# A change to a kernel

A Trainium2 kernel in raw Bass. Each change is traced through the code before it is run; then its result is given, and at the end why.

## The inputs

From the reference program:

~~~python
kernel_name = 'mk_conv_seq_d2_conv_nchw256_8379a1'
_drawn_inputs = setup_inputs
def setup_inputs(seed: int = 0):
    np.random.seed(seed)
    _w = jnp.asarray
    def _rec_inputs():
        import jax
        import jax.numpy as jnp
        _gk = jax.random.key(seed)
        x = -0.0002928 + 1 * jax.random.normal(jax.random.fold_in(_gk, 1), (4, 256, 64, 64), jnp.float32)
        return x
    x = _rec_inputs()
    def _L0_conv_setup():
        import jax, jax.numpy as jnp
        import numpy as np
        from jax import lax
        B, C, H, W = (4, 256, 64, 64)
        DN = ('NCHW', 'OIHW', 'NCHW')
        key = jax.random.key(seed)
        k1, k2, k3, k4, k5 = jax.random.split(key, 5)
        x = jax.random.normal(k1, (B, C, H, W), dtype=jnp.float32)
        w1 = jax.random.normal(k2, (128, C, 7, 7), dtype=jnp.float32) * 0.02
        b1 = jax.random.normal(k3, (128,), dtype=jnp.float32) * 0.02
        w2 = jax.random.normal(k4, (49, 128, 1, 1), dtype=jnp.float32) * 0.02
        b2 = jax.random.normal(k5, (49,), dtype=jnp.float32) * 0.02
        return {'x': x, 'w1': w1, 'b1': b1, 'w2': w2, 'b2': b2}
    _L0_conv_all = _L0_conv_setup()
    _L0_conv_in = {k: v for k, v in _L0_conv_all.items() if k in ('w1', 'b1', 'w2', 'b2', )}
    del _L0_conv_all
    def _L1_conv_setup():
        import jax, jax.numpy as jnp
        import numpy as np
        LN_EPS = 1e-05
        key = jax.random.key(seed)
        k0, k1, k2, k3, k4 = jax.random.split(key, 5)
        B_, F_, H_, T_ = (8, 256, 64, 512)
        S = 32
        x = jax.random.normal(k0, (B_, F_, H_, T_), dtype=jnp.float32)
        A = 0.1 * jax.random.normal(k1, (S, S), dtype=jnp.float32)
        Bvec = 0.1 * jax.random.normal(k2, (S,), dtype=jnp.float32)
        Cmat = 0.1 * jax.random.normal(k3, (S, F_), dtype=jnp.float32)
        D = 0.1 * jax.random.normal(k4, (F_,), dtype=jnp.float32)
        ln_w = jnp.ones((F_,), dtype=jnp.float32)
        ln_b = jnp.zeros((F_,), dtype=jnp.float32)
        return {'x': x, 'A': A, 'Bvec': Bvec, 'Cmat': Cmat, 'D': D, 'ln_w': ln_w, 'ln_b': ln_b}
    _L1_conv_all = _L1_conv_setup()
    _L1_conv_in = {k: v for k, v in _L1_conv_all.items() if k in ('A', 'Bvec', 'Cmat', 'D', 'ln_w', 'ln_b', )}
    del _L1_conv_all
    return {
        "x": x,
        "L0_conv_w1": _L0_conv_in["w1"],
        "L0_conv_b1": _L0_conv_in["b1"],
        "L0_conv_w2": _L0_conv_in["w2"],
        "L0_conv_b2": _L0_conv_in["b2"],
        "L1_conv_A": _L1_conv_in["A"],
        "L1_conv_Bvec": _L1_conv_in["Bvec"],
        "L1_conv_Cmat": _L1_conv_in["Cmat"],
        "L1_conv_D": _L1_conv_in["D"],
        "L1_conv_ln_w": _L1_conv_in["ln_w"],
        "L1_conv_ln_b": _L1_conv_in["ln_b"],
    }
def setup_inputs(seed=0):
    import zlib
    import numpy as np
    out = dict(_drawn_inputs(seed))
    spreads = {'L1_conv_ln_w': (1.0, 0.2), 'L1_conv_ln_b': (0.0, 0.1)}
    factors = {'L0_conv_b1': 8.0, 'L0_conv_b2': 3.067}
    for name, (base, spread) in spreads.items():
        noise = np.random.default_rng([zlib.crc32(name.encode()), seed]).standard_normal(out[name].shape)
        drawn = base * np.exp(spread * noise) if base else spread * noise
        out[name] = jnp.asarray(drawn.astype(out[name].dtype))
    for name, factor in factors.items():
        out[name] = (out[name] * factor).astype(out[name].dtype)
    return out
~~~

## The kernel

This version passes the check below. Parts that the changes do not touch are left out, as marked.

~~~python
from contextlib import ExitStack
import concourse.bass as bass
from concourse import mybir
F32 = mybir.dt.float32
F16 = mybir.dt.float16
U32 = mybir.dt.uint32
ALU = mybir.AluOpType
ACT = mybir.ActivationFunctionType
AX = mybir.AxisListType.X
ABSMAX = bass.bass_isa.ReduceOp.absmax
P = 128
BATCH, CH, HEIGHT, WIDTH = 4, 256, 64, 64
HALVES = CH // P
# ... lines 14 to 18 left out
ROWS, COLS = HEIGHT // 2, WIDTH // 2
# ... lines 20 to 23 left out
TILES = 2 * (ROWS // 4)
TROWS, TCOLS = 8, 16
XROWS, XTILES = ROWS // TROWS, COLS // TCOLS
STAGES = XROWS * XTILES
BROWS = TROWS + 2 * PAD
BCOLS = TCOLS + PAD
BANK = 512
LO = 64
# ... lines 32 to 34 left out
SEL_AT = K7 * TCOLS + TCOLS - 1
SEL_STEP = SEL_AT + (K7 - 1) * TCOLS + K7
SEL_WIDTH = (len(SEL_TAPS) - 1) * SEL_STEP + 2 * SEL_AT + (K7 - 1) * TCOLS + K7
SEL_DONE = 2 * len(SEL_TAPS) + 1
SPREAD = tuple(((c, None), (c + 1, None)) for c in range(0, TCOLS, 2))
# ... lines 40 to 43 left out
WIN = ROWS // 4
# ... lines 45 to 66 left out
SETS = 13
# ... lines 68 to 70 left out
STREAMS = {"A0": (0, 32, 0), "A1": (64, 96, 0), "A2": (0, 32, 1), "B0": (32, 64, 0), "B1": (32, 48, 1)}
# ... lines 72 to 77 left out
TILE = 32
# ... lines 79 to 94 left out
def conv_seq_kernel(nc, x, w1, b1, w2, b2, A, Bvec, Cmat, D, ln_w, ln_b, out):
    with ExitStack() as ctx:
        def sb(name, shape, dt=F32):
            return ctx.enter_context(nc.sbuf_tensor(name, shape, dt))
        def sem(name):
            return ctx.enter_context(nc.semaphore(name))
        xv = x.rearrange("b (h p) (r e) w -> b e h p r w", p=P, e=2)
        ov = out.rearrange("b (h p) (r e) w -> b e h p r w", p=P, e=2)
        id32 = sb("id32", [P, P])
        id16 = sb("id16", [P, P], F16)
        sel = sb("sel", [P, SEL_WIDTH], F16)
        ones = sb("ones", [P, P])
        eps = sb("eps", [P, 1])
        mask = sb("mask", [P, 1])
        W = sb("W", [P, SETS, BLOCK_STEPS, 2 * REL], F16)
        bias = sb("bias", [P, 1])
        winv = sb("winv", [P, 1])
        yc = sb("yc", [P, HALVES, WIDTH])
        dcol = sb("dcol", [P, HALVES])
        lnw = sb("lnw", [P, HALVES])
        lnb = sb("lnb", [P, HALVES])
        raw0 = sb("raw0", [P, HALVES, PROWS, WIDTH])
        R = [sb(f"R{i}", [P, BUFFER_WINS[i], HALVES, WIDTH]) for i in range(6)]
        V = [sb(f"V{i}", [P, 2, 2, WIN + 1, HALVES, COLS], F16) for i in range(RING)]
        Z = sb("Z", [P, 2, WIN, 4, COLS])
        ev = sb("ev", [P, BANK])
        amx = sb("amx", [P, 2, HALVES])
        aall = sb("aall", [P, 2, HALVES])
        sc = sb("sc", [P, 2, 8])
        with ExitStack() as early:
            def tmp(name, shape, dt=F32):
                return early.enter_context(nc.sbuf_tensor(name, shape, dt))
            def ptmp(name, shape):
                return early.enter_context(nc.psum_tensor(name, shape, F32))
# ... lines 129 to 136 left out
            b2row = tmp("b2row", [1, TAPS])
            gmax = tmp("gmax", [P, HALVES * GROUPS])
            tops = tmp("tops", [P, HALVES + 1])
            mrow = tmp("mrow", [HALVES + 1, 1])
            mdiag = tmp("mdiag", [HALVES + 1, HALVES + 1])
            wsc = tmp("wsc", [P, 10])
            powA = tmp("powA", [STATE, 2, 2, STATE])
            states = tmp("states", [STATE, WIDTH])
            cm = tmp("cm", [STATE, CH])
            pst = ptmp("pst", [P, 2, BANK])
# ... lines 147 to 153 stand in the diff
        xs = sb("xs", [P, HALVES * TROWS * 2 * TCOLS])
        band = sb("band", [P, 2, 2 * XROWS, BROWS, 2 * BCOLS], F16)
        tg = sb("tg", [P, HALVES, 16, WIDTH])
        o = sb("o", [P, 2, HALVES, 16, WIDTH])
        chs = sb("chs", [P, 2 * BANK])
        ds = sb("ds", [P, HALVES])
        E = chs[:, 0:16 * TAPS].rearrange("p (i k) -> p i k", k=TAPS)
        raw = (raw0, raw1)
# ... lines 162 to 167 stand in the diff
        wk = ctx.enter_context(nc.psum_tensor("wk", [P, 2, BANK], F32))
        ms16 = ms[:].bitcast(F16)
        cv16 = cv[:].bitcast(F16)
        last_banks = [wk[:, 0, :], wk[:, 1, :]] + [cv[:, i, :] for i in range(4)]
        spread_out = lambda m, s: spread_bank(m, s)[:, 0:2 * XROWS * BROWS * 4].rearrange(
            "p (n e c) -> p n e c", e=2, c=2)
        edge_out = lambda m, s: spread_bank(m, s)[:, 0:2 * XROWS * BROWS * len(SPREAD[s])].rearrange(
            "p (n c) -> p n c", c=len(SPREAD[s]))
        def band_step(low, s):
            rows = band[:, low].rearrange("p n r x -> p (n r) x")
            if s < TCOLS // 2:
                return rows.rearrange("p n (y z) -> p n y z", z=2)[:, :, s:s + 12:11, :]
            first = TCOLS if s == TCOLS // 2 else TCOLS + len(SPREAD[s - 1])
            return rows[:, :, first:first + len(SPREAD[s])]
        sum_of_step = lambda m, s: (spread_out if s < TCOLS // 2 else edge_out)(m, s)
        spread_bank = lambda m, r: last_banks[r % 6] if m == LAST else wk[:, r % 2, :]
        apply_bank = lambda m, y: last_banks[(0, 1, 4, 5, 2, 3, 0, 1)[y]] if m == LAST else wk[:, y % 2, :]
# ... lines 185 to 196 left out
        w_high, w_low = sem("w_high"), sem("w_low")
# ... lines 198 to 201 left out
        xs_in = [sem("tile_rows_in_0"), sem("tile_rows_in_1"), sem("tile_rows_in_2")]
# ... lines 203 to 210 left out
        y_done, xs_made, t_made = sem("y_done"), sem("xs_made"), sem("t_made")
# ... lines 212 to 215 left out
        ln_done, rstd, normed, affine = sem("ln_done"), sem("rstd"), sem("normed"), sem("affine_done")
        o_free = sem("out_dma")
# ... lines 218 to 222 left out
        xt_done, xt_high, xt_low = sem("x_turned"), sem("x_turned_high"), sem("x_turned_low")
# ... lines 224 to 236 left out
        def v_array(n, a, low):
            return slot(n, a)[:, low, :, 0:ARRAY_WINS[a]].rearrange("p w t h c -> p w t (h c)")
        def v_flat(n, a, low):
            return slot(n, a)[:, low, :, 0:ARRAY_WINS[a]].rearrange("p w t h c -> p w (t h c)")
# ... lines 241 to 245 left out
        def comp_row(h, row):
            i = next(i for i, rows in enumerate(COMP_GROUPS) if row in rows)
# ... lines 248 to 250 left out
        GN = P * K7
        products = lambda h, i: (unused[:, 4096:4096 + GROUPS * GN], w1raw[:, 0, 0:GROUPS * GN])[h][:, i * GN:i * GN + GN]
        quarter = lambda t, i, h: t[:, i // 2, h, 8 * (i % 2):8 * (i % 2) + 8, :].rearrange("p r w -> p (r w)")
        square_of = lambda i, h: R[i][:].rearrange("p t h w -> p (t h w)")[:, h * BANK:(h + 1) * BANK]
        applied_scale = lambda n: 6 + n // 2 % 2
        column = lambda a: a.rearrange("(p o) -> p o", o=1)
        block = ctx.enter_context(nc.Block())
        @block.sync
        def _(sp):
# ... lines 260 to 273 stand in the diff
                             w1.rearrange("m (h c) a b -> h m (c a b)", h=HALVES)[h]).then_inc(s_w1[h], 16)
                sp.dma_start(raw0[:, h, PAD:PAD + ROWS, :], xv[0, 0, h]).then_inc(first_in[h], 16)
            sp.wait_ge(s_comp, HALVES * GROUPS)
            sp.wait_ge(s_gmax, HALVES * GROUPS)
            for g in range(3):
                for h in range(HALVES):
# ... lines 280 to 290 stand in the diff
                    sp.dma_start(ov[BATCH - 1, 1, h, :, 8 * i:8 * i + 8, :],
                                 o[:, i // 2, h, 8 * (i % 2):8 * (i % 2) + 8, :]).then_inc(o_free, 16)
            sp.wait_ge(o_free, 64 * UNITS + 16 * HALVES * QUARTERS)
        @block.gpsimd
        def _(pool):
            def amax(n, par):
                pool.wait_ge(amax_part, 2 * n + 2)
                nc.gpsimd.partition_all_reduce(aall[:, par, :], amx[:, par, :], P, ABSMAX).then_inc(amax_all, 1)
            def difference(buffer, par, j):
# ... lines 300 to 339 left out
            def border(rows):
                for r in (0, PAD + ROWS):
                    nc.gpsimd.memset(rows[:, :, r:r + PAD, :], 0.0).then_inc(s_border, 1)
            def constants():
                for n, t in enumerate((id32, id16)):
# ... lines 345 to 351 left out
            def selections():
                nc.gpsimd.memset(sel[:, :], 0.0).then_inc(s_sel, 1)
                for n, base in enumerate((0, -LO)):
                    pool.wait_ge(s_sel, len(SEL_TAPS) * n + 1)
                    for s, (v0, v1) in enumerate(SEL_TAPS):
                        at = s * SEL_STEP + SEL_AT
                        v = sel[:, at:at + K7 * TCOLS].rearrange("p (u c) -> p u c", u=K7)[:, :, v0:v1]
# ... lines 359 to 394 left out
        def _(pe):
            def startup_read():
                pe.wait_ge(s_wcp, HALVES * ROW_COPIES)
                pe.wait_ge(s_u, HALVES * ROW_SUMS)
            def conv(n, first, last, cold=False):
                for d in range(first, last):
                    b, s = d // DSTEPS, 2 * (d % DSTEPS)
                    if d % DSTEPS == 0:
                        pe.wait_ge(vlo, ARRAYS * n + BLOCK_ARRAYS[b])
                        if cold:
                            pe.wait_ge(w_low, 2 * BLOCK_PARTS[b])
                        if cold and b == 0:
# ... lines 407 to 416 left out
                    for g, t, kind, later in ROUNDS:
                        total, a, ws, t0 = BLOCKS[b][g]
                        k0, k1, low = STREAMS[kind]
# ... lines 420 to 422 left out
                        to = cv[TILE * t:TILE * t + k1 - k0, bank_of(n)[total], :]
                        ins = pe.matmul(to.rearrange("p (w t c) -> p w t c", w=2, c=COLS)[:, :, :, c0:c1],
                                        W[:, ws, h * K7 + v, k0:k1],
                                        slot(n, a)[:, low, :, t0:t0 + WIN, h, c0 + v - PAD:c1 + v - PAD],
                                        skip_group_check=True, tile_position=(0, TILE * t),
                                        start=(b == SUM_FIRST[total] and s == 0 and (g, t) not in begun),
                                        stop=(b == SUM_LAST[total] and s == BLOCK_STEPS - 2 and not left[g, t]))
                        begun.add((g, t))
                    if d % DSTEPS == DSTEPS - 1:
                        ins.then_inc(conv_done, 1)
            ROUNDS_LEFT = {(g, t): sum(1 for r in ROUNDS if r[:2] == (g, t)) for g in (X, Y) for t in range(4)}
# ... lines 434 to 440 stand in the diff
                    ins = pe.transpose(wk[:, t // 4, (t % 4) * P:(t % 4 + 1) * P],
                                       Z[:, w, t].rearrange("p k c -> p (k c)"), id32[:, :])
                ins.then_inc(lt_ready, 1)
            def turn_attention(m, g):
                pe.wait_ge(soft, SOFT * m + SOFT)
                pe.wait_ge(normed, 4 * m + 4)
                for t in range(4):
                    for w in range(2):
                        c = w * 4 * P + t * P
                        ins = pe.transpose(ms16[:, g, c:c + P], HL[:, w * WIN + 4 * g + t, :], id16[:, :])
                ins.then_inc(ht_ready, 1)
            def spread(m, r):
# ... lines 453 to 457 left out
                for k, (c, edge) in enumerate(SPREAD[r]):
                    v = 3 - c if c < PAD else c - 6 if c > TCOLS - PAD - 1 else 0
                    for row in range(BROWS):
                        f = v * SEL_STEP + (BROWS - 1 - row) * TCOLS + BCOLS - 1 - c
                        last = row + TROWS * (XROWS - 1) + 1
                        if edge is None:
                            to = sum_of_step(m, r).rearrange("p (w j r) e c -> p w j r e c", w=2, j=XROWS)[:, :, :, row, :, k]
                            attention = AT[:, :, row:last:TROWS, c:c + TCOLS + 1:TCOLS]
                        else:
                            to = sum_of_step(m, r).rearrange("p (w j r) c -> p w j r c", w=2, j=XROWS)[:, :, :, row, k]
                            attention = AT[:, :, row:last:TROWS, c + TCOLS * edge]
                        ins = pe.matmul(to, sel[:, f:f + P], attention, start=True, stop=True)
                ins.then_inc(sel_done, 1)
            def apply(m, y):
# ... lines 472 to 477 stand in the diff
                    pe.wait_ge(xs_made, 8 * m + y - 1)
                begin = True
                out_rows = apply_bank(m, y).rearrange("p (r c) -> p r c", c=COLS)
                last = (XROWS // 2 if q == 0 else XROWS - 1, XTILES - 1)
                for j in range(XROWS):
                    r0, r1 = max(TROWS * j - PAD, 16 * q), min(TROWS * j + TROWS + PAD, 16 * q + 16)
                    if r0 >= r1:
                        continue
# ... lines 486 to 492 stand in the diff
                            begin = False
                ins.then_inc(y_done, 1)
            def sums_of_columns():
                for e in range(2):
                    ins = pe.matmul(ms[LO * e:LO * e + LO, 0, :], ones[:, 0:LO], chs[:, e * BANK:(e + 1) * BANK],
                                    tile_position=(0, LO * e), skip_group_check=True, start=True, stop=True)
                return ins
            def mean(m, q):
                pe.wait_ge(os_made, 2 * m + q + 1)
                if q:
                    pe.wait_ge(normed, 4 * m + 6)
                sums_of_columns().then_inc(mean_done, 1)
            def variance(m, q):
# ... lines 506 to 526 stand in the diff
                if m:
                    variance(m - 1, 1)
                turn_logits(m, 0)
                conv(n, 3, 5)
                turn_logits(m, 1)
                conv(n, 5, 19)
                turn_attention(m, 0)
                turn_attention(m, 1)
                conv(n, 19, 21)
# ... lines 536 to 548 left out
                spread(m, 9)
                conv(n, 27, 30)
                apply(m, 0)
                apply(m, 1)
                apply(m, 2)
                apply(m, 3)
                apply(m, 4)
                apply(m, 5)
                conv(n, 30, 33)
# ... lines 558 to 576 stand in the diff
                pe.matmul(pst[0:STATE, 0, 0:n], powA[:, j % 2, 1, :], states[:, 0:n], start=True, stop=True)
                pe.matmul(pst[0:STATE, 0, 64:96], powA[:, j % 2, 1, :], powA[:, j % 2, 0, :], start=True, stop=True)
                pe.matmul(pst[0:STATE, 0, 128:160], powA[:, j % 2, 0, :], powA[:, j % 2, 1, :],
                          start=True, stop=True).then_inc(s_pow, 1)
            def product(g):
                h, i = g // GROUPS, g % GROUPS
                if i == 0:
                    pe.wait_ge(s_w2s, 4)
                    pe.wait_ge(s_w1[h], 16)
                w1h = w1raw[:, h, :].rearrange("m (c t) -> m c t", t=TAPS)
                for a in range(CHUNKS):
                    if g:
                        pe.wait_ge(s_pcopy, CHUNKS * (g - 1) + a + 1)
                    for e, u in enumerate(COMP_GROUPS[i]):
                        ins = pe.matmul(pprod[LO * e:LO * e + LO, a, 0:LO * K7].rearrange("p (c v) -> p c v", v=K7),
                                        w2t[:, :], w1h[:, LO * a:LO * a + LO, u * K7:u * K7 + K7],
                                        tile_position=(0, LO * e), skip_group_check=True, start=True, stop=True)
                    ins.then_inc(s_prod, 1)
            def composite(g):
# ... lines 596 to 601 left out
                for v in range(K7):
                    last = pe.transpose(pcomp[:, g % 2, v * P:v * P + k],
                                        products(h, i)[0:k, :].rearrange("p (c v) -> p v c", v=K7)[:, v, :],
                                        id32[0:k, 0:k])
                last.then_inc(s_comp, 1)
            def turn_w2():
                pe.wait_ge(s_ident, 2)
                pe.wait_ge(s_w2, 16)
                pe.transpose(pst[:, 1, 0:TAPS], w2raw[:, :], id32[0:TAPS, 0:TAPS]).then_inc(s_w2t, 1)
            def turn_a():
                pe.wait_ge(s_scan_in, 48)
                pe.transpose(pst[0:STATE, 0, 0:STATE], powA[:, 0, 0, :], id32[0:STATE, 0:STATE]).then_inc(s_at, 1)
            def turn_maxima():
                pe.wait_ge(amax_part, 2)
                pe.wait_ge(s_gmax, HALVES * GROUPS + 1)
                pe.transpose(pst[0:HALVES + 1, 1, XM:XM + P], tops[:, :], id32[:, :]).then_inc(s_xturn, 1)
# ... lines 618 to 628 left out
            def scan_outputs():
                pe.wait_ge(s_powc, 3 * SCAN_STEPS + 1)
                for h in range(HALVES):
                    last = pe.matmul(pst[:, 0, h * WIDTH:(h + 1) * WIDTH], cm[:, h * P:(h + 1) * P], states[:, :],
                                     start=True, stop=True)
                last.then_inc(s_yc, 1)
# ... lines 635 to 659 left out
            product(6)
            composite(5)
            product(7)
            composite(6)
            composite(7)
            keep_warm(0)
            turn_maxima()
            spread_maxima()
            scan_outputs()
# ... lines 669 to 688 stand in the diff
            pe.wait_ge(late_cleared, 3)
            for n in range(1, UNITS):
                unit(n, n % 2)
            m = UNITS - 1
            variance(m - 1, 1)
# ... lines 694 to 700 stand in the diff
                                       Z[:, w, t].rearrange("p k c -> p (k c)"), id32[:, :])
                ins.then_inc(lt_ready, 1)
            def keep_running(w):
                if w == 0:
                    pe.wait_ge(l_soft, 2)
                if w == 3:
                    pe.wait_ge(normed, 4 * m + 4)
                bank = ms[:, 0, :] if w == 3 else wk[:, 0, :]
                for _ in range(IDLE_MATMULS[w]):
                    pe.matmul(bank[:, 0:5 * 2 * REL], id16[:, :], W[:, 0, 0:5, :].rearrange("p s k -> p (s k)"),
                              start=True, stop=True)
            def last_attention(w):
                pe.wait_ge(l_soft, (16, 20)[w])
                for t in range(WIN):
                    ins = pe.transpose(cv16[:, 2 + w, t * P:(t + 1) * P], HL[:, w * WIN + t, :], id16[:, :])
                ins.then_inc(ht_ready, 1)
# ... lines 717 to 731 left out
            def last_mean_half(i, h):
                pe.wait_ge(l_res, 6 + 2 * h)
                ins = pe.matmul(mean_bank(i), ones[:, :], quarter(o, i, h), start=(h == 0), stop=(h == 1),
                                skip_group_check=True)
                if h:
                    ins.then_inc(q_mean, 1)
            def last_variance(i):
# ... lines 739 to 746 left out
                for k, part in enumerate(parts):
                    ins = pe.matmul(var_bank(i), ones[:, :], part, start=(k == 0), stop=(k == len(parts) - 1))
                ins.then_inc(q_var, 1)
# ... lines 750 to 763 left out
        def _(act):
            def v_high(n, par, a, cold=False):
                if not (cold and a < RING):
# ... lines 767 to 770 left out
                nc.scalar.activation(v_array(n, a, 0), array(a), ACT.Identity, scale=sc[:, par, 3:4]).then_inc(vhi, 1)
            def sum_copy(n, par, s, dst, steps):
# ... lines 773 to 779 left out
                nc.scalar.activation(dst, summed(n, s), ACT.Identity, bias=add, scale=sc[:, par, 5:6]).then_inc(z_evac, 1)
# ... lines 781 to 786 left out
            def bound(n, par, h):
                act.wait_ge(raw_in[par], 16 * n + (16 if par else 0))
                if n == 1:
                    act.wait_ge(w_low, 2 * SETS)
                if h:
                    act.wait_ge(amax_part, 2 * n + 1)
                elif n >= 2:
                    act.wait_ge(ss_made, 2 * (n - 2))
                nc.scalar.activation(tg[:].rearrange("p h r w -> p (h r w)"),
                                     raw[par][:, h, PAD:PAD + ROWS, :].rearrange("p r w -> p (r w)"), ACT.Abs,
                                     accum_out=amx[:, par, h:h + 1]).then_inc(amax_part, 1)
            def fetch_rows(n, g):
# ... lines 799 to 812 stand in the diff
                for i in range(first, last):
                    nc.scalar.activation(E[:, i, :], E[:, i, :], ACT.Exp, bias=st[:, 1, i:i + 1],
                                         accum_out=st[:, 2, i:i + 1]).then_inc(exp_done, 1)
            def attention_high(m):
                act.wait_ge(soft, SOFT * m + 10)
                nc.scalar.copy(HL[:, :, 0:TAPS], E[:, :, :]).then_inc(hl_hi, 1)
            def turned_attention(m, g):
                act.wait_ge(ht_ready, 2 * m + g + 1)
# ... lines 821 to 826 stand in the diff
                q, h, w = y // 4, y // 2 % 2, y % 2
                if y == 0:
                    act.wait_ge(o_free, 64 * m + 64)
                act.wait_ge(y_done, 8 * m + y + 1)
                nc.scalar.activation(o[:, q, h, :, w:WIDTH:2], wk[:, y % 2, :].rearrange("p (r c) -> p r c", c=COLS),
                                     ACT.Identity, scale=sc[:, par, applied_scale(m):applied_scale(m) + 1]
                                     ).then_inc(xs_made, 1)
            def gelu(m, q, h):
                act.wait_ge(t_made, 4 * m + 2 * q + h + 1)
# ... lines 836 to 856 left out
            SPREAD = ((ms[0:LO, 1, :], ms[LO:P, 0, :]), (ms[LO:P, 1, :], ms[LO:P, 0, :]), (ms[LO:P, 0, :], ms[0:LO, 0, :]))
# ... lines 858 to 863 left out
            def scale_shift(m, q, h):
                act.wait_ge(normed, 4 * m + 2 * q + h + 5)
                nc.scalar.activation(o[:, q, h], o[:, q, h], ACT.Identity, bias=lnb[:, h:h + 1],
                                     scale=lnw[:, h:h + 1]).then_inc(affine, 1)
            def unit(n, par, nxt=True):
# ... lines 869 to 902 left out
                fetch_rows(n, 0)
                fetch_rows(n, 1)
                fetch_rows(n, 2)
# ... lines 906 to 910 left out
                if nxt:
                    v_high(n + 1, other, 0)
                attended(m, other, 3)
                gelu(m, 0, 0)
                gelu(m, 0, 1)
                attended(m, other, 4)
                attended(m, other, 5)
                gelu(m, 1, 0)
                attended(m, other, 6)
# ... lines 920 to 948 stand in the diff
                    act.wait_ge(amax_part, 2)
                    act.wait_ge(s_wscale, 11)
                    act.wait_ge(s_comp, GROUPS)
                for s in PART_ORDER[first:last]:
                    src, scale, step = weight_source(s)
                    if step:
                        act.wait_ge(s_u, step)
                    else:
                        act.wait_ge(s_wcp, HALVES * ROW_COPIES)
# ... lines 958 to 968 left out
            for dst, src in ((lnw, ln_w), (lnb, ln_b)):
                for h in range(HALVES):
                    act.dma_start(dst[:, h:h + 1], column(src[h * P:(h + 1) * P])).then_inc(o_free, 16)
# ... lines 972 to 1041 left out
            product_bound(6)
            first_bound(1)
            product_bound(7)
            weights_high(0, 1)
            v_high(0, 0, 0, cold=True)
            weights_high(1, 2)
            v_high(0, 0, 1, cold=True)
            v_high(0, 0, 2, cold=True)
            weights_high(2, 4)
            v_high(0, 0, 3, cold=True)
# ... lines 1052 to 1085 stand in the diff
            for n in range(1, UNITS - 1):
                unit(n, n % 2)
            unit(7, 1, nxt=False)
            m = UNITS - 1
            def last_exponentials(w):
                act.wait_ge(l_soft, 5 * w + 5)
                of = E[:, w * WIN:(w + 1) * WIN].rearrange("p i k -> p (i k)")
                nc.scalar.activation(of, of, ACT.Exp).then_inc(l_exp, 1)
            def last_high(w):
                act.wait_ge(l_soft, (14, 19)[w])
# ... lines 1096 to 1150 left out
        def _(dve):
# ... lines 1152 to 1216 left out
            def v_low(n, par, a):
                dve.wait_ge(vhi, ARRAYS * n + a + 1)
                dve.wait_ge(row_made, ROW_STEPS * n + ARRAY_READY[a])
                nc.vector.scalar_tensor_tensor(out=v_flat(n, a, 1), in0=array_flat(a), scalar=sc[:, par, 3:4],
                                               in1=v_flat(n, a, 0), op0=ALU.mult, op1=ALU.subtract).then_inc(vlo, 1)
            def scales(n, par):
                dve.wait_ge(amax_all, n + 1)
                s = lambda c, k=1: sc[:, par, c:c + k]
# ... lines 1225 to 1232 left out
                                        ALU.mult).then_inc(scale_steps, 1)
                dve.wait_ge(scale_steps, SCALES * n + 3)
                nc.vector.tensor_scalar(s(3), s(2), X_SCALE, None, ALU.mult).then_inc(scale_steps, 1)
                dve.wait_ge(scale_steps, SCALES * n + 5)
            def logit_scales(n, par):
                if not n:
                    dve.wait_ge(s_mask, 2)
                nc.vector.tensor_scalar(sc[:, par, 4:5], sc[:, par, 1:2], winv[:, :], 1 / X_SCALE, ALU.mult,
                                        ALU.mult).then_inc(scale_steps, 1)
# ... lines 1242 to 1251 stand in the diff
                dve.wait_ge(conv_done, NBLOCKS * n + SUM_LAST[s] + 1)
                dve.wait_ge(z_step, ZSTEPS * n + steps)
                nc.vector.scalar_tensor_tensor(out=out, in0=summed(n, s, p0, p1), scalar=sc[0:p1 - p0, par, scale:scale + 1],
                                               in1=other, op0=ALU.mult, op1=op).then_inc(z_step, 1)
            def fold_in(n, par, row, s, steps):
                add_sum(n, par, row, s, row, ALU.add, steps, p0=3 * TILE, p1=P)
            def combine(n, out, a, factor, b, op, steps):
                dve.wait_ge(z_step, ZSTEPS * n + steps)
                nc.vector.scalar_tensor_tensor(out=out, in0=a, scalar=factor, in1=b, op0=ALU.mult,
# ... lines 1261 to 1274 left out
            def logits_rows(n, first):
                if first:
# ... lines 1277 to 1289 left out
            def gather_taps(m, w):
# ... lines 1291 to 1294 left out
                a = wk[:].rearrange("p b (t e k) -> p (b t) k e", e=P // TA, k=TA)[:, :, :, 0:2]
                nc.vector.tensor_reduce(dst[:, :, 0:TA], a, AX, ALU.add).then_inc(soft, 1)
                b = wk[:].rearrange("p b (t e k) -> p (b t) k e", e=P // TB, k=TB)[:, :, :, 4:8]
# ... lines 1298 to 1321 left out
            def gelu_args(m, q, h, nxt=True):
                dve.wait_ge(xs_made, 8 * m + 4 * q + 2 * h + 2)
# ... lines 1324 to 1346 left out
            def unit(n, par, nxt=True):
# ... lines 1348 to 1400 left out
                    make_u2(n + 1, other)
                gelu_args(m, 0, 1)
                residual(m, 0, 0)
                residual(m, 0, 1)
                gelu_args(m, 1, 0)
                logits_2(n, par)
                residual(m, 1, 0)
                gelu_args(m, 1, 1)
                logits_rows(n, True)
# ... lines 1410 to 1436 stand in the diff
            def add_row(h, out, product, factor, other, op, after):
                if after:
                    dve.wait_ge(s_u, ROW_SUMS * h + after)
                flat3 = lambda a: a.rearrange("p (v k) -> p v k", v=K7)
                nc.vector.scalar_tensor_tensor(out=flat3(out), in0=product, scalar=factor, in1=flat3(other), op0=ALU.mult,
                                               op1=op).then_inc(s_u, 1)
            def row_sums(h, row):
                g, p = comp_row(h, row)
                u, w = lambda i: ut[:, i, h, :], lambda r: wc[:, r, h, :]
# ... lines 1446 to 1468 left out
            def maximum_rows():
# ... lines 1470 to 1472 left out
                nc.vector.tensor_scalar(mdiag[:, :], id32[0:HALVES + 1, 0:HALVES + 1], mrow[:, 0:1], None,
# ... lines 1474 to 1493 left out
            def weights_low(first, last):
                for n, s in enumerate(PART_ORDER[first:last], start=first):
# ... lines 1496 to 1498 left out
                    for at, k0, k1 in ((LO, 0, TA), (REL, TA, REL)):
                        nc.vector.scalar_tensor_tensor(out=part[:, :, at:at + k1 - k0], in0=src[:, :, k0:k1],
                                                       scalar=scale, in1=part[:, :, k0:k1], op0=ALU.mult,
                                                       op1=ALU.subtract).then_inc(w_low, 1)
# ... lines 1503 to 1550 left out
            weights_low(0, 1)
            v_low(0, 0, 1)
            weights_low(1, 2)
            relative_bias()
            make_x2_plus(0)
            weights_low(2, 4)
            v_low(0, 0, 2)
            v_low(0, 0, 3)
            make_x2_minus(0)
# ... lines 1560 to 1572 stand in the diff
            v_low(0, 0, 7)
            weights_low(8, 9)
            make_q2(0)
            logits_1(0, 0)
# ... lines 1577 to 1586 stand in the diff
            v_low(0, 0, 9)
            make_u0(1, 1)
            weights_low(12, 13)
            make_x1_plus(1)
            v_low(0, 0, 10)
            make_x1_minus(1)
            make_u2(1, 1)
# ... lines 1594 to 1609 stand in the diff
            for n in range(1, UNITS - 1):
                unit(n, n % 2)
            unit(7, 1, nxt=False)
            m = UNITS - 1
            logits_i(m, 1)
            logits_0(m, 1)
            def last_shift(w):
                dve.wait_ge(lt_ready, 2 * m + w + 1)
                if w == 0:
                    dve.wait_ge(var_done, 2 * m)
                turned = (wk[:], cv[:, 0:2, :])[w]
# ... lines 1621 to 1659 left out
            scale_of_last = sc[:, 1, applied_scale(m):applied_scale(m) + 1]
# ... lines 1661 to 1681 left out
            def last_args(y):
# ... lines 1683 to 1688 left out
                dve.wait_ge(y_done, 8 * m + y + 1)
# ... lines 1690 to 1694 left out
            def last_residual(y):
                q, h, w = y // 4, y // 2 % 2, y % 2
                if y == 0:
                    dve.wait_ge(o_free, 64 * m + 64)
# ... lines 1699 to 1744 left out
~~~

## The check

Each version is built for the chip and then run in the instruction-level simulator with its race detector on. The run must end, and the outputs must be finite and agree with the reference within bounds. A version can fail by a data race, a semaphore race, a deadlock, NaN or inf, wrong values, a read of memory that it has not written, or a refusal by the build. The simulator fills memory that was never written with NaN and refuses most reads of bytes that still belong to an earlier tile.

## Change 1, to the kernel above

~~~diff
--- before.py
+++ after.py
@@ -147,7 +147,7 @@
             pcomp = ptmp("pcomp", [P, 2, 2 * BANK])
             pprod = ptmp("pprod", [P, CHUNKS, BANK])
         raw1 = sb("raw1", [P, HALVES, PROWS, WIDTH])
-        XT = sb("XT", [P, 2, TILES, HALVES, P], F16)
+        XT = sb("XT", [P, STAGES, 2, 2, HALVES, P], F16)
         HL = sb("HL", [P, 16, P], F16)
         AT = sb("AT", [P, 2, ROWS + 2 * PAD, COLS], F16)
         st = sb("st", [P, 5, 16])
@@ -162,6 +162,9 @@
         stages = [AT[:, w, PAD:PAD + ROWS, :].rearrange("p r c -> p (r c)").bitcast(F32) for w in range(2)] + [xs[:, :]]
         tile_rows = lambda n, g, h: xv[n // 2, n % 2, h][:, TROWS * (g // XTILES):TROWS * (g // XTILES) + TROWS,
                                                          2 * TCOLS * (g % XTILES):2 * TCOLS * (g % XTILES) + 2 * TCOLS]
+        XS = band[:].rearrange("p l n r x -> p (l n r x)")[:, 0:STAGES * 4 * HALVES * P].rearrange(
+            "p (g l f) -> p g l f", g=STAGES, l=2)
+        columns_of = lambda k: stages[k % 3].rearrange("p (i c w) -> p w i c", c=TCOLS, w=2)
         stage = lambda k: stages[k % 3].rearrange("p (h r c) -> p h r c", h=HALVES, r=TROWS)
         ms = ctx.enter_context(nc.psum_tensor("ms", [P, 2, BANK], F32))
         cv = ctx.enter_context(nc.psum_tensor("cv", [P, 4, BANK], F32))
@@ -260,14 +263,18 @@
             def load(n, par, b):
                 for h in range(HALVES):
                     sp.dma_start(raw[par][:, h, PAD:PAD + ROWS, :], xv[b, par, h]).then_inc(raw_in[par], 16)
-            def store(n, par, b, q):
-                for h in range(HALVES):
-                    sp.wait_ge(affine, 4 * (n - 1) + 2 * q + h + 1)
-                    sp.dma_start(ov[b, 1 - par, h, :, 16 * q:16 * q + 16, :], o[:, q, h]).then_inc(o_free, 16)
+            def store(n, par, b, q, h):
+                sp.wait_ge(affine, 4 * (n - 1) + 2 * q + h + 1)
+                sp.dma_start(ov[b, 1 - par, h, :, 16 * q:16 * q + 16, :], o[:, q, h]).then_inc(o_free, 16)
             def next_load(n, par, b):
                 sp.wait_ge(pool_rows, POOL_ROWS * n)
-                sp.wait_ge(xt_done, 8 * n)
                 load(n + 1, 1 - par, b)
+            def turn_x(n, first, last):
+                for g in range(first, last):
+                    k = STAGES * n + g
+                    sp.wait_ge(xt_low, k + 1)
+                    sp.dma_start_transpose(XT[:, g].rearrange("p l w h c -> p (l w h) c"),
+                                           XS[:, g].rearrange("p l f -> p (l f)")).then_inc(xt_done, 16)
             sp.dma_start(w2raw[:, :], w2.rearrange("k m a b -> k (m a b)")).then_inc(s_w2, 16)
             for h in range(HALVES):
                 sp.dma_start(w1raw[:, h, :],
@@ -280,11 +287,17 @@
                     sp.dma_start(stage(g)[:, h], tile_rows(0, g, h)).then_inc(xs_in[g], 16)
             load(1, 1, 0)
             next_load(1, 1, 1)
+            turn_x(0, 0, STAGES)
             for n in range(1, UNITS):
-                store(n, n % 2, (n - 1) // 2, 0)
+                b = (n - 1) // 2
+                turn_x(n, 0, 4)
+                store(n, n % 2, b, 0, 0)
+                turn_x(n, 4, STAGES)
+                store(n, n % 2, b, 0, 1)
                 if n < UNITS - 2:
                     next_load(n + 1, (n + 1) % 2, (n + 2) // 2)
-                store(n, n % 2, (n - 1) // 2, 1)
+                store(n, n % 2, b, 1, 0)
+                store(n, n % 2, b, 1, 1)
             for i in range(QUARTERS):
                 for h in range(HALVES):
                     sp.wait_ge(q_done[h], i + 1)
@@ -434,7 +447,8 @@
             def turn_logits(m, w):
                 if w == 0:
                     pe.wait_ge(z_step, ZSTEPS * m + ZSTEPS)
-                    pe.wait_ge(xt_low, 8 * m + 8)
+                    if m:
+                        pe.wait_ge(xs_made, 8 * m)
                 else:
                     pe.wait_ge(soft, SOFT * m + 2)
                 for t in range(WIN):
@@ -472,6 +486,7 @@
                 q, h, w = y // 4, y // 2 % 2, y % 2
                 if y == 0:
                     pe.wait_ge(blo, 10 * m + 10)
+                    pe.wait_ge(xt_done, 16 * STAGES * (m + 1))
                 if m == LAST and y >= 6:
                     pe.wait_ge(l_res, y - 5)
                 if m < LAST and y >= 2:
@@ -486,7 +501,7 @@
                     for e in range(XTILES):
                         to = out_rows[:, r0 - 16 * q:r1 - 16 * q, (COLS - BCOLS) * e:(COLS - BCOLS) * e + BCOLS]
                         for k, (xl, bl) in enumerate(((0, 0), (1, 0), (0, 1))):
-                            ins = pe.matmul(to, XT[:, xl, 2 * (XTILES * j + e) + w, h, :],
+                            ins = pe.matmul(to, XT[:, XTILES * j + e, xl, w, h, :],
                                             band[:, bl, XROWS * w + j, r0 - TROWS * j + PAD:r1 - TROWS * j + PAD,
                                                  BCOLS * e:BCOLS * e + BCOLS],
                                             start=begin, stop=(k == 2 and (j, e) == last), skip_group_check=True)
@@ -506,21 +521,6 @@
                 pe.wait_ge(ss_made, 2 * m + q + 1)
                 pe.wait_ge(d_made, 4 * m + 2 * q + 2)
                 sums_of_columns().then_inc(var_done, 1)
-            def turn_x(n, par, g, cold=False):
-                if cold and g == 0:
-                    startup_read()
-                if g < 2 and not cold:
-                    pe.wait_ge(xs_made, 8 * n - 1 + g)
-                if g >= 2:
-                    pe.wait_ge(xt_low, 8 * n + g - 1)
-                k = STAGES * n + g
-                pe.wait_ge(xs_in[k % 3], 32 * (k // 3) + 32)
-                for w in range(2):
-                    for h in range(HALVES):
-                        c = (w * HALVES + h) * P
-                        rows = stage(k)[:, h].rearrange("p r c -> p (r c)")
-                        ins = pe.transpose(wk[:, g % 2, c:c + P], rows[:, w:2 * P:2], id32[:, :])
-                ins.then_inc(xt_done, 1)
             def unit(n, par):
                 m = n - 1
                 conv(n, 0, 3)
@@ -558,19 +558,11 @@
                 apply(m, 6)
                 apply(m, 7)
                 mean(m, 0)
-                turn_x(n, par, 0)
-                turn_x(n, par, 1)
                 conv(n, 33, 40)
-                turn_x(n, par, 2)
-                turn_x(n, par, 3)
                 variance(m, 0)
                 conv(n, 40, 45)
-                turn_x(n, par, 4)
                 mean(m, 1)
-                turn_x(n, par, 5)
                 conv(n, 45, 49)
-                turn_x(n, par, 6)
-                turn_x(n, par, 7)
             def scan_step(j):
                 n = 1 << j
                 pe.wait_ge(s_powc, 3 * j + 1)
@@ -669,20 +661,12 @@
             keep_warm(1)
             bias_products()
             conv(0, 0, 6, cold=True)
-            turn_x(0, 0, 0, cold=True)
             conv(0, 6, 10, cold=True)
-            turn_x(0, 0, 1, cold=True)
             conv(0, 10, 16, cold=True)
-            turn_x(0, 0, 2, cold=True)
             conv(0, 16, 26, cold=True)
-            turn_x(0, 0, 3, cold=True)
             conv(0, 26, 30, cold=True)
-            turn_x(0, 0, 4, cold=True)
-            turn_x(0, 0, 5, cold=True)
             conv(0, 30, 44, cold=True)
-            turn_x(0, 0, 6, cold=True)
             conv(0, 44, 46, cold=True)
-            turn_x(0, 0, 7, cold=True)
             conv(0, 46, 49, cold=True)
             pe.wait_ge(s_sel, SEL_DONE)
             pe.wait_ge(s_const, 2)
@@ -694,7 +678,8 @@
             def last_logits(w):
                 if w == 0:
                     pe.wait_ge(z_step, ZSTEPS * m + ZSTEPS)
-                    pe.wait_ge(xt_low, 8 * m + 8)
+                    if m:
+                        pe.wait_ge(xs_made, 8 * m)
                 to = (wk, cv)[w]
                 for t in range(WIN):
                     ins = pe.transpose(to[:, t // 4, (t % 4) * P:(t % 4 + 1) * P],
@@ -799,14 +784,15 @@
                 k = STAGES * n + g
                 if g < 3:
                     act.wait_ge(sel_done, STEPS * n)
-                    act.wait_ge(xt_done, STAGES * n)
-                else:
-                    act.wait_ge(xt_done, k - 2)
+                act.wait_ge(xt_low, k - 2)
                 for h in range(HALVES):
                     act.dma_start(stage(k)[:, h], tile_rows(n, g, h)).then_inc(xs_in[k % 3], 16)
-            def turned_x(n, par, g):
-                act.wait_ge(xt_done, 8 * n + g + 1)
-                nc.scalar.activation(XT[:, 0, 2 * g:2 * g + 2].rearrange("p t h c -> p (t h c)"), wk[:, g % 2, :],
+            def x_high(n, par, g):
+                k = STAGES * n + g
+                act.wait_ge(xs_in[k % 3], 32 * (k // 3) + 32)
+                if not g:
+                    act.wait_ge(y_done, 8 * n) if n else act.wait_ge(w_low, 2 * SETS)
+                nc.scalar.activation(XS[:, g, 0].rearrange("p (w i c) -> p w i c", w=2, c=TCOLS), columns_of(k),
                                      ACT.Identity, scale=sc[:, par, 3:4]).then_inc(xt_high, 1)
             def exponentials(m, first, last):
                 act.wait_ge(soft, SOFT * m + 7)
@@ -821,6 +807,8 @@
                 nc.scalar.copy(AT[:, :, PAD + 16 * g:PAD + 16 * g + 16, :].rearrange("p w r c -> p w (r c)"),
                                ms16[:, g, :].rearrange("p (w f) -> p w f", w=2)).then_inc(at_copy, 1)
             def band_high(m, r):
+                if not r:
+                    act.wait_ge(xt_done, 16 * STAGES * (m + 1))
                 act.wait_ge(sel_done, 10 * m + r + 1)
                 nc.scalar.copy(band_step(0, r), sum_of_step(m, r)).then_inc(bhi, 1)
             def attended(m, par, y):
@@ -920,29 +908,29 @@
                 attended(m, other, 7)
                 spread_mean(m, 0)
                 gelu(m, 1, 1)
-                turned_x(n, par, 0)
+                x_high(n, par, 0)
                 fetch_rows(n, 3)
                 square(m, 0, 0)
-                turned_x(n, par, 1)
+                x_high(n, par, 1)
                 fetch_rows(n, 4)
                 square(m, 0, 1)
-                turned_x(n, par, 2)
+                x_high(n, par, 2)
                 fetch_rows(n, 5)
                 inverse_deviation(m, 0)
-                turned_x(n, par, 3)
+                x_high(n, par, 3)
                 fetch_rows(n, 6)
                 if nxt:
                     v_high(n + 1, other, 1)
                 scale_shift(m, 0, 0)
-                turned_x(n, par, 4)
+                x_high(n, par, 4)
                 fetch_rows(n, 7)
                 spread_mean(m, 1)
                 table_of_ln()
-                turned_x(n, par, 5)
+                x_high(n, par, 5)
                 square(m, 1, 0)
                 square(m, 1, 1)
-                turned_x(n, par, 6)
-                turned_x(n, par, 7)
+                x_high(n, par, 6)
+                x_high(n, par, 7)
                 scale_shift(m, 0, 1)
             def weights_high(first, last):
                 if first == 0:
@@ -1052,34 +1040,34 @@
             weights_high(4, 8)
             v_high(0, 0, 4)
             v_high(0, 0, 5)
-            turned_x(0, 0, 0)
-            fetch_rows(0, 3)
             weights_high(8, 10)
             sum_1(0, 0)
-            turned_x(0, 0, 1)
-            fetch_rows(0, 4)
             v_high(0, 0, 6)
             v_high(0, 0, 7)
             v_high(0, 0, 8)
-            turned_x(0, 0, 2)
-            fetch_rows(0, 5)
             v_high(0, 0, 9)
             weights_high(10, 11)
-            turned_x(0, 0, 3)
-            fetch_rows(0, 6)
             sum_2(0, 0)
             weights_high(11, 12)
             v_high(0, 0, 10)
             weights_high(12, 13)
-            turned_x(0, 0, 4)
-            fetch_rows(0, 7)
-            turned_x(0, 0, 5)
             bound(1, 1, 0)
             bound(1, 1, 1)
             v_high(1, 1, 0)
             v_high(1, 1, 1)
-            turned_x(0, 0, 6)
-            turned_x(0, 0, 7)
+            x_high(0, 0, 0)
+            fetch_rows(0, 3)
+            x_high(0, 0, 1)
+            fetch_rows(0, 4)
+            x_high(0, 0, 2)
+            fetch_rows(0, 5)
+            x_high(0, 0, 3)
+            fetch_rows(0, 6)
+            x_high(0, 0, 4)
+            fetch_rows(0, 7)
+            x_high(0, 0, 5)
+            x_high(0, 0, 6)
+            x_high(0, 0, 7)
             act.wait_ge(late_cleared, 3)
             act.wait_ge(o_free, 64)
             act.preload_act_table_set("natural_log_exp_and_others")
@@ -1242,10 +1230,11 @@
                 dve.wait_ge(scale_steps, SCALES * n + 6)
                 nc.vector.tensor_scalar(sc[:, par, 5:6], sc[:, par, 4:5], mask[:, :], None,
                                         ALU.mult).then_inc(scale_steps, 1)
-            def turned_x_low(n, par, g):
-                dve.wait_ge(xt_high, 8 * n + g + 1)
-                low, high = (XT[:, l, 2 * g:2 * g + 2].rearrange("p t h c -> p (t h c)") for l in (1, 0))
-                nc.vector.scalar_tensor_tensor(out=low, in0=wk[:, g % 2, :], scalar=sc[:, par, 3:4], in1=high,
+            def x_low(n, par, g):
+                k = STAGES * n + g
+                dve.wait_ge(xt_high, k + 1)
+                low, high = (XS[:, g, l].rearrange("p (w i c) -> p w i c", w=2, c=TCOLS) for l in (1, 0))
+                nc.vector.scalar_tensor_tensor(out=low, in0=columns_of(k), scalar=sc[:, par, 3:4], in1=high,
                                                op0=ALU.mult, op1=ALU.subtract).then_inc(xt_low, 1)
             ev3 = ev[:, :].rearrange("p (i c) -> p i c", c=COLS)
             def add_sum(n, par, out, s, other, op, steps, p0=0, p1=P, scale=4):
@@ -1410,27 +1399,27 @@
                 centre(m, 0, 0)
                 residual(m, 1, 1)
                 centre(m, 0, 1)
-                turned_x_low(n, par, 0)
+                x_low(n, par, 0)
                 if nxt:
                     make_y1_plus(n + 1)
-                turned_x_low(n, par, 1)
+                x_low(n, par, 1)
                 logits_rows(n, False)
                 if nxt:
                     make_y1_minus(n + 1)
                 logits_d(n, par)
-                turned_x_low(n, par, 2)
+                x_low(n, par, 2)
                 normalise(m, 0, 0)
                 normalise(m, 0, 1)
-                turned_x_low(n, par, 3)
+                x_low(n, par, 3)
                 if nxt:
                     v_low(n + 1, other, 0)
                     v_low(n + 1, other, 1)
+                x_low(n, par, 4)
                 centre(m, 1, 0)
                 centre(m, 1, 1)
-                turned_x_low(n, par, 4)
-                turned_x_low(n, par, 5)
-                turned_x_low(n, par, 6)
-                turned_x_low(n, par, 7)
+                x_low(n, par, 5)
+                x_low(n, par, 6)
+                x_low(n, par, 7)
             def product_maxima():
                 dve.wait_ge(s_gmax, HALVES * GROUPS)
                 nc.vector.tensor_reduce(tops[:, HALVES:HALVES + 1], gmax[:, :], AX, ALU.max).then_inc(s_gmax, 1)
@@ -1560,13 +1549,11 @@
             weights_low(4, 5)
             v_low(0, 0, 4)
             weights_low(5, 6)
-            turned_x_low(0, 0, 0)
             make_y2_plus(0)
             v_low(0, 0, 5)
             logit_scales(0, 0)
             fold_1(0, 0)
             make_y2_minus(0)
-            turned_x_low(0, 0, 1)
             weights_low(6, 7)
             v_low(0, 0, 6)
             weights_low(7, 8)
@@ -1577,10 +1564,8 @@
             make_q3(0)
             weights_low(9, 10)
             v_low(0, 0, 8)
-            turned_x_low(0, 0, 2)
             weights_low(10, 11)
             make_q1(0)
-            turned_x_low(0, 0, 3)
             logits_2(0, 0)
             weights_low(11, 12)
             make_u1(1, 1)
@@ -1594,16 +1579,20 @@
             scales(1, 1)
             make_y1_plus(1)
             make_y1_minus(1)
-            turned_x_low(0, 0, 4)
             logits_rows(0, True)
-            turned_x_low(0, 0, 5)
             logits_rows(0, False)
             v_low(1, 1, 0)
             v_low(1, 1, 1)
             logits_d(0, 0)
-            turned_x_low(0, 0, 6)
             logit_scales(1, 1)
-            turned_x_low(0, 0, 7)
+            x_low(0, 0, 0)
+            x_low(0, 0, 1)
+            x_low(0, 0, 2)
+            x_low(0, 0, 3)
+            x_low(0, 0, 4)
+            x_low(0, 0, 5)
+            x_low(0, 0, 6)
+            x_low(0, 0, 7)
             dve.wait_ge(late_cleared, 3)
             dve.wait_ge(s_d_in, 32)
             dve.wait_ge(normed, 4)
~~~

### Trace

**Step 1: the hunks in order.**
- `XT` becomes `[P, STAGES, 2, 2, HALVES, P]` F16.
- New views: `XS` over `band`, and `columns_of` over `stages`.
- SP: `store` is split per `h`. `next_load` loses `xt_done`. `turn_x` becomes `dma_start_transpose`, adding 16 to `xt_done`.
- SP loop: transposes go between the stores.
- PE: `turn_logits` and `last_logits` swap `xt_low` for `xs_made >= 8*m`. `apply` waits `xt_done` and reindexes `XT`. `turn_x` and its calls go.
- ACT: `fetch_rows` waits `xt_low >= k - 2`. `x_high` writes `XS`. `band_high` waits at r = 0. Calls are reordered.
- DVE: `x_low` replaces `turned_x_low`. Unit 0's calls go last, and `x_low(n, par, 4)` precedes `centre(m, 1, *)`.

**Step 2: sizes.** Old `XT` is 2·16·2·128 = 8192 elements and new `XT` is 8·2·2·2·128 = 8192, so later addresses do not move. With PAD = 3 (`PAD:PAD + ROWS`, K7 = 7), BROWS = 14 and BCOLS = 19. `band` holds 2·8·14·38 = 8512 elements and `XS` takes 8·4·2·128 = 8192. It fits.

**Step 3: does the layout agree?** A stage is (h, r, 32 columns), 512 floats. `(i c w)` with c = 16, w = 2 gives i = 16 = (h, r). `XS[:, g, l]` is then w·256 + h·128 + r·16 + c. The transpose takes 128 rows of 1024 columns into eight 128×128 blocks in order (l w h), so `XT[pos, g, l, w, h, channel]` results. `apply` reads `XT[:, XTILES * j + e, xl, w, h, :]`: g = 2j + e matches `g // XTILES`, `g % XTILES`. Old tile 2g + w held the same values. Scaling and the high/low split before rather than after an exact transpose give the same numbers.

**Step 4: are the operands legal?** The DMA is SBUF to SBUF, 2-byte, 128 partitions, from SP, as the Trainium skill's DMA page requires. Each block of g is 2048 bytes, so 32-byte alignment rests on the tensor bases; the allocator's rounding is not printed. All transposes come from SP, so two transposing streams never coexist. On DVE, `x_low` uses w, i, c. In `in0`, i steps 32 and c steps 2 over 16, so i and c merge to 256 steps of 2; the output is contiguous. The Trainium skill does not state this instruction's dimension limit. All operands are in SBUF and start at partition 0.

**Step 5: can band data and XS collide?** `x_high(n, 0)` waits `y_done >= 8n`; for n = 1 that is 8, all applies of m = 0, the last readers of that band. `x_low` waits `xt_high >= k + 1`, and SP waits `xt_low >= k + 1`. Going back, `band_high(m, 0)` waits `xt_done >= 128(m + 1)`: 128 for m = 0, 512 for m = 3, 1024 for m = 7. No transpose of unit m+1 can add before `y_done` 8(m+1), which comes after those band writes, so only the full total meets the wait. Several transposes in flight share the semaphore, but only totals are awaited.

Does stale XS survive in `band`? Steps s = 0..7 write x = 2s, 2s+1, 2s+22, 2s+23, covering 0–15 and 22–37. The first edge step starts at 16, the second right after it. The remaining six columns depend on the left-out `SPREAD` lines, but `band` is exactly 38 wide with no gap, and the earlier version needed them written too.

**Step 6: XT reuse.** `turn_x(n, g)` writes only after `xt_low`, which follows `y_done >= 8n`; apply(n-1) has finished reading. `apply(m, 0)` waits all eight transposes of m. Ordered both ways.

**Step 7: stage reuse.** Stage k overwrites k-3, whose last reader is `x_low` number k-3, count k-2. For k = 8: `xt_low >= 6`; k = 10: 8; k = 15: 13. Exact. The AT stages also wait `sel_done >= STEPS*n` for g < 3. ACT's attention writes follow `soft` of the next unit, which DVE makes after its `x_low` calls.

**Step 8: wk banks after removal of the PE transposes.** Removed waits: `startup_read`, `xs_made >= 8n-1+g`, `xt_low`, `xs_in`. The next wk writer after apply 6 and 7 is `turn_logits(m, 0)`, now with `xs_made >= 8*m`; m = 1 gives 8, all of `attended(0, ·)`. For m = 0, the old tenants of wk were the startup products. `z_step` at ZSTEPS follows the whole of conv(0) and DVE's startup row work, so their readers are done. `last_logits` waits 56. `xs_in` moves to ACT: k = 3 waits 32·1+32 = 64 on sem 0, and DVE follows through `xt_high`.

**Step 9: can ACT and DVE block each other?** ACT `fetch_rows(n, 3)` needs `x_low` 0. DVE reaches it after `centre(m, 0, 1)`, fed by `spread_mean(m, 0)`, which ACT issued earlier. Fetch 4 needs `x_low` 1. Fetch 5 needs `x_low` 2, after `logits_d`, which needs convolution results; PE's `variance(m, 0)` needs squares, both before fetch 5 on ACT, and centres already made. Fetch 6 needs `x_low` 3, after `normalise(m, 0, *)`, fed by `inverse_deviation(m, 0)`, earlier on ACT. Fetch 7 needs `x_low` 4, after `v_low(n + 1, other, 1)`, whose `v_high` precedes it. Had `x_low` 4 stayed after `centre(m, 1, *)`, ACT would wait before its own `spread_mean(m, 1)`; the move closes that.

**Step 10: the SP queue.** In loop n = 1, transposes 0–3 need x_low 0–3, and `store(q=0, h=0)` needs `scale_shift(m, 0, 0)`, before `x_high` 4. Transposes 4–7 finish with unit 1, then `store(0, 1)` with ACT's last call. `next_load(2, ...)` brings unit 3, first needed in unit 2. Stores q = 1 wait on unit 2's ACT, and unit 2's `band_high(1, 0)` needs only transposes already issued. The last trip, n = 7, has the same shape. No cycle.

**Step 11: startup.** `next_load(1, 1, 1)` now waits only `pool_rows` before refilling raw0; whether that count covers DVE reads of raw0 sits in left-out lines. Later loads come after `xt_low` waits. XS in unit 0 may lie over startup tensors; `w_low >= 2 * SETS` covers weight reads, and ACT's earlier `sum_1`/`sum_2` follow PE's startup matmuls. `late_cleared` targets are not printed.

**Step 12: weighing.** No printed line yields a fault. The riskiest new access is `x_high` writing `XS` into `band`, closed by `y_done >= 8n` and the `xt_done` wait in `band_high`. Residual risks are raw0's shortened wait, DVE pattern rank and transpose alignment. The forecast is a pass.

Verdict before the run: it passes the check (chance of passing: 70 in 100).

### Result

The version passed the check. It also gave the right result on a Trainium2 chip.

## Why change 1 passed

A near version deadlocked:

~~~text
DeadlockException: Deadlock detected!
simulate(): machine quiescent with 5 timeline(s) still parked — deadlock:
  Core 0: ACT waits for DVE, DVE waits for ACT.
  Core 0: ACT is stuck at I-13352 (DMACopy, kernel.py:789): x_turned_low (Sem196) is 12 and must be >= 13. DVE I-15296 (TensorScalarPtr, kernel.py:1237) would add 1, but comes 4 instructions after I-15289, where DVE is stuck; 51 more instructions would add to it.
  Core 0: DVE is stuck at I-15289 (EventSemaphore, just before kernel.py:1330): mean_spread (Sem167) is 3 and must be >= 6. ACT I-13355 (TensorCopy, kernel.py:851) would add 1, but comes 2 instructions after I-13352, where ACT is stuck; 38 more instructions would add to it.
[cut]
~~~

From that version to this one:

~~~diff
--- before.py
+++ after.py
@@ -1415,7 +1415,7 @@
                     v_low(n + 1, other, 0)
                     v_low(n + 1, other, 1)
+                x_low(n, par, 4)
                 centre(m, 1, 0)
                 centre(m, 1, 1)
-                x_low(n, par, 4)
                 x_low(n, par, 5)
                 x_low(n, par, 6)
~~~

The rule comes from the code: `fetch_rows` now waits `act.wait_ge(xt_low, k - 2)`, so ACT's next tile load depends on a DVE step. The tightest place is `fetch_rows(n, 7)`. For n = 1, k is 15 and the wait is for 13, which only `x_low(1, par, 4)` supplies. ACT issues `spread_mean(m, 1)` after that load, and DVE's `centre(m, 1, 0)` needs its result.

This version runs `x_low(n, par, 4)` before `centre(m, 1, 0)`. Its own input comes from `x_high(n, par, 4)`, which ACT issues before `fetch_rows(n, 7)`, so no cycle forms.

The near version had the two centres first. ACT I-13352, a DMACopy, stood at `x_turned_low` 12, needing 13. The adder, DVE I-15296, came 4 instructions after I-15289, where DVE waited for `mean_spread` 6 with 3 reached. ACT I-13355, which would add to it, lay 2 instructions behind the stuck load. The message names both engines and both semaphores; moving one line breaks the circle.

Before the change the same load waited on `xt_done`, met by PE's `turn_x(n, par, 4)`. Of DVE's tile steps, that waited only for `xt_low >= 8 * n + 3`, given by `x_low`'s predecessor `turned_x_low(n, par, 2)`, which stood ahead of `centre(m, 1, 0)`.

The trace in hindsight. The forecast was right. Step 9 decided it: it named fetch 7, `x_low` 4 and `spread_mean(m, 1)`, and said that the move closes the cycle, which is what the near run shows. Step 11 left open raw0's shortened wait, and step 4 the DVE pattern rank and the transpose alignment; the check and the chip run raised no fault over any of them. Step 5's six middle columns rested on left-out `SPREAD` lines, step 8's claim that startup readers of `wk` are finished rested partly on left-out lines, and step 10's timing of the q = 1 stores rested on the left-out start of the next unit.

To carry over. When a buffer-refill wait is moved from one engine's semaphore to another's, take each refill in turn and check that the step it now waits for does not stand, in its own engine's order, behind something the waiting engine issues only after the refill.
